# A change to a kernel

A Trainium2 kernel in Tile for eight cores. Each change is traced through the code before it is run; then its result is given, and at the end why.

## The inputs

From the reference program:

~~~python
kernel_name = 'mk_sandwich_d1_jaxref_r8_7b3f67'
_drawn_inputs = setup_float32
def setup_float32(seed: int=0):
    np.random.seed(seed)
    _w = jnp.asarray
    def _L0_attn_setup():
        import jax, jax.numpy as jnp
        import numpy as np
        B, S, D, H, HD = (2, 256, 128, 16, 64)
        key = jax.random.key(0)
        ks = jax.random.split(key, 5)
        sc = 1.0 / np.sqrt(D)
        return {'x': jax.random.normal(ks[0], (B, S, D), jnp.float32), 'Wq': jax.random.normal(ks[1], (D, H, HD), jnp.float32) * sc, 'bq': jnp.zeros((H, HD), jnp.float32), 'Wk': jax.random.normal(ks[2], (D, H, HD), jnp.float32) * sc, 'bk': jnp.zeros((H, HD), jnp.float32), 'Wv': jax.random.normal(ks[3], (D, H, HD), jnp.float32) * sc, 'bv': jnp.zeros((H, HD), jnp.float32), 'Wo': jax.random.normal(ks[4], (H, HD, D), jnp.float32) * (1.0 / np.sqrt(H * HD)), 'bo': jnp.zeros((D,), jnp.float32)}
    _L0_attn_in = _L0_attn_setup()
    def _L0_ffn_setup():
        import jax, jax.numpy as jnp
        import numpy as np
        D_MODEL, D_FF, RANK = (128, 512, 32)
        B, S = (4, 512)
        key = jax.random.key(0)
        ks = jax.random.split(key, 7)
        return {'x': jax.random.normal(ks[0], (B, S, D_MODEL), dtype=jnp.float32), 'U1': jax.random.normal(ks[1], (D_MODEL, RANK), dtype=jnp.float32) * 0.02, 'V1': jax.random.normal(ks[2], (RANK, D_FF), dtype=jnp.float32) * 0.02, 'b1': jnp.zeros((D_FF,), dtype=jnp.float32), 'U2': jax.random.normal(ks[3], (D_FF, RANK), dtype=jnp.float32) * 0.02, 'V2': jax.random.normal(ks[4], (RANK, D_MODEL), dtype=jnp.float32) * 0.02, 'b2': jnp.zeros((D_MODEL,), dtype=jnp.float32)}
    _L0_ffn_in = _L0_ffn_setup()
    _d = {'L0_attn_x': _L0_attn_in['x'], 'L0_attn_Wq': _L0_attn_in['Wq'], 'L0_attn_bq': _L0_attn_in['bq'], 'L0_attn_Wk': _L0_attn_in['Wk'], 'L0_attn_bk': _L0_attn_in['bk'], 'L0_attn_Wv': _L0_attn_in['Wv'], 'L0_attn_bv': _L0_attn_in['bv'], 'L0_attn_Wo': _L0_attn_in['Wo'], 'L0_attn_bo': _L0_attn_in['bo'], 'L0_ffn_U1': _L0_ffn_in['U1'], 'L0_ffn_V1': _L0_ffn_in['V1'], 'L0_ffn_b1': _L0_ffn_in['b1'], 'L0_ffn_U2': _L0_ffn_in['U2'], 'L0_ffn_V2': _L0_ffn_in['V2'], 'L0_ffn_b2': _L0_ffn_in['b2']}
    _x0 = _d['L0_attn_x']
    _d['L0_attn_x'] = jax.random.normal(jax.random.fold_in(jax.random.key(0), 1), (2, 2048, 128), dtype=_x0.dtype)
    del _x0
    return _d
def setup_float32(seed=0):
    import zlib
    import numpy as np
    out = dict(_drawn_inputs(seed))
    spreads = {'L0_attn_bq': (0.0, 0.269),
     'L0_attn_bk': (0.0, 0.8),
     'L0_attn_bv': (0.0, 0.1),
     'L0_attn_bo': (0.0, 0.1),
     'L0_ffn_b1': (0.0, 0.408),
     'L0_ffn_b2': (0.0, 0.1)}
    factors = {'L0_ffn_U1': 8.0, 'L0_ffn_V1': 8.0, 'L0_ffn_U2': 3.36, 'L0_ffn_V2': 2.795}
    for name, (base, spread) in spreads.items():
        noise = np.random.default_rng([zlib.crc32(name.encode()), seed]).standard_normal(out[name].shape)
        drawn = base * np.exp(spread * noise) if base else spread * noise
        out[name] = jnp.asarray(drawn.astype(out[name].dtype))
    for name, factor in factors.items():
        out[name] = (out[name] * factor).astype(out[name].dtype)
    return out
def setup_inputs():
    return {k: jnp.asarray(v).astype(jnp.bfloat16) for k, v in setup_float32(0).items()}
~~~

## The kernel

This version passes the check below. Parts that the changes do not touch are left out, as marked.

~~~python
import concourse.bass as bass
import concourse.tile as tile
from concourse import mybir
from concourse.masks import make_identity
F32 = mybir.dt.float32
BF16 = mybir.dt.bfloat16
I32 = mybir.dt.int32
OP = mybir.AluOpType
AF = mybir.ActivationFunctionType
AX = mybir.AxisListType
EPS = 1e-5
NB, S, D, H, HD, FF = 2, 2048, 128, 16, 64, 512
QB = 512
NT = S // QB
KT = S // 128
NCH = NB * NT
NF = NCH // 2
WPACK = 3 * 128 + 16
DEN_MAX = 1e28
def input_shard_spec():
    heads = ("core_a", "core_b", "hbm")
    return {
        "L0_attn_Wq": (None, heads, None),
        "L0_attn_Wk": (None, heads, None),
        "L0_attn_Wv": (None, heads, None),
        "L0_attn_bq": (heads, None),
        "L0_attn_bk": (heads, None),
        "L0_attn_bv": (heads, None),
    }
class Kernel:
    def __init__(self, tc, ins, out):
        self.tc, self.nc, self.ins, self.out = tc, tc.nc, ins, out
    def build(self):
        tc = self.tc
        with (
            tc.sbuf_pool(name="consts", bufs=1) as self.const,
            tc.sbuf_pool(name="acts", bufs=1) as self.acts,
            tc.sbuf_pool(name="work", bufs=2) as self.work,
            tc.sbuf_pool(name="small", bufs=3) as self.small,
            tc.psum_pool(name="ps_s", bufs=2) as self.ps_s,
            tc.psum_pool(name="ps_acc", bufs=1) as self.ps_acc,
            tc.psum_pool(name="ps_m", bufs=2) as self.ps_m,
        ):
            with (
                tc.sbuf_pool(name="pp", bufs=24) as self.pp,
                tc.sbuf_pool(name="tree", bufs=14) as self.tree,
                tc.manual_schedule(),
            ):
                self.attention()
            with tc.sbuf_pool(name="exact", bufs=1) as self.acts:
                self.fallback()
    def load_x(self, eng, b, g):
        t = self.const.tile([128, 4, D], BF16, name=f"xg{b}_{g}")
        eng.dma_start(
            out=t[:], in_=self.ins["L0_attn_x"][b, g * QB : (g + 1) * QB, :].rearrange("(p n) d -> p n d", n=4)
        )
        self.xg[b, g] = t
    def load_first(self):
        nc, const, ins = self.nc, self.const, self.ins
        self.xg, self.w, self.bqk = {}, {}, {}
        def weight(eng, nm):
            wt = const.tile([128, 128], BF16, name=f"w{nm}")
            eng.dma_start(out=wt[:], in_=ins["L0_attn_W" + nm].rearrange("d h k -> d (h k)"))
            self.w[nm] = wt
        def bias(eng, nm):
            bt = const.tile([128, 1], BF16, name=f"b{nm}")
            eng.dma_start(out=bt[:], in_=ins["L0_attn_b" + nm].rearrange("h (k o) -> (h k) o", o=1))
            self.bqk[nm] = bt
# ... lines 69 to 76 left out
        self.bvb = const.tile([128, 128], BF16, name="bvb")
# ... lines 78 to 83 left out
        self.rows = const.tile([1, 128 + 128 + 512], BF16, name="rows")
# ... lines 85 to 87 left out
    def first_consts(self):
        nc, const = self.nc, self.const
        self.ident = const.tile([128, 128], BF16, name="ident")
        make_identity(nc, self.ident[:])
        self.nhalf = const.tile([128, 16], F32, name="nhalf")
        nc.gpsimd.memset(self.nhalf[:], -0.5)
        self.epsc = const.tile([128, 1], F32, name="epsc")
        nc.gpsimd.memset(self.epsc[:], EPS)
        self.ones = const.tile([1, 128], BF16, name="ones")
        nc.gpsimd.memset(self.ones[:], 1.0)
        self.onec = const.tile([128, 1], BF16, name="onec")
        nc.gpsimd.memset(self.onec[:], 1.0)
    def load_late(self):
        nc, const, ins = self.nc, self.const, self.ins
        q = nc.sync
        self.wo0 = const.tile([128, 8, D], BF16, name="wo0")
        q.dma_start(out=self.wo0[:], in_=ins["L0_attn_Wo"].rearrange("(r h) k m -> (h k) r m", h=2))
        q.dma_start(out=self.bo, in_=ins["L0_attn_bo"].rearrange("(o k) -> o k", o=1))
        q.dma_start(out=self.b2, in_=ins["L0_ffn_b2"].rearrange("(o k) -> o k", o=1))
        q.dma_start(out=self.b1, in_=ins["L0_ffn_b1"].rearrange("(o k) -> o k", o=1))
        self.b1c = const.tile([128, 4], BF16, name="b1c")
        q.dma_start(out=self.b1c[:], in_=ins["L0_ffn_b1"].rearrange("(f p) -> p f", p=128))
        self.u1 = const.tile([128, 32], BF16, name="u1")
        q.dma_start(out=self.u1[:], in_=ins["L0_ffn_U1"][:, :])
        self.v1 = const.tile([32, FF], BF16, name="v1")
        q.dma_start(out=self.v1[:], in_=ins["L0_ffn_V1"][:, :])
        self.u2 = const.tile([128, 4, 32], BF16, name="u2")
        q.dma_start(out=self.u2[:], in_=ins["L0_ffn_U2"].rearrange("(f p) r -> p f r", p=128))
        self.v20 = const.tile([32, D], BF16, name="v20")
        q.dma_start(out=self.v20[:], in_=ins["L0_ffn_V2"][:, :])
        pid = q.partition_id()
        xr = ins["L0_attn_x"].rearrange("b (t p s) d -> (b t) s p d", s=8, p=64)
        self.xo = const.tile([128, NF, D], BF16, name="xo")
        for ch in range(NCH):
            f, cc = divmod(ch, 2)
            q.dma_start(
                out=self.xo[cc * 64 : cc * 64 + 64, f, :],
                in_=xr[ch, bass.ds(pid, 1), :, :].rearrange("s p d -> (s p) d"),
            )
    UNIT = 0.93
    def grab(self):
        me = object()
        self.waitq.append(me)
        while not self.free_at or self.waitq[0] is not me or min(self.free_at) > self.now + 0.6:
            yield
        self.waitq.pop(0)
        self.free_at.remove(min(self.free_at))
    def pe(self, cost, ready=0.0):
        while ready > self.now + 0.6 or self.pe_used + cost > self.pe_room:
            yield
        self.pe_used += cost
        return self.now + 0.8 + self.pe_used
    def tick(self, n=1.0):
        self.now += n * self.UNIT
        self.turn = not self.turn
        self.pe_used, self.pe_room = 0.0, 0.58 if self.turn else 0.0
    def dv(self, cost, ready=0.0):
        while ready > max(self.qv, self.now) + 0.6 or self.qv > self.now + 1.3:
            yield
        self.qv = max(self.qv, self.now, ready) + cost
        return self.qv + 0.1
    def po(self, cost, ready=0.0):
        while ready > max(self.qg, self.now) + 0.3 or self.qg > self.now + 2.5:
            yield
        self.qg = max(self.qg, self.now, ready) + cost
        return self.qg + 0.1
    def until(self, ready):
        while ready > self.now:
            yield
    def drop(self):
        self.free_at.append(self.qv + 0.1)
    def mm_tile(self, shape, dtype, name):
        return self.ps_m.tile(shape, dtype, name=name, tag="m")
    def centred(self, src, shape, name):
        nc, const = self.nc, self.const
        dst = const.tile(shape, BF16, name=name)
        n = shape[1] if len(shape) == 3 else 1
        m = const.tile([shape[0], n, 1], F32, name=name + "m")
        s3 = src if len(shape) == 3 else src.unsqueeze(1)
        d3 = dst[:] if len(shape) == 3 else dst[:].unsqueeze(1)
        nc.vector.tensor_reduce(out=m[:, :, 0], in_=s3, op=OP.add, axis=AX.X)
        nc.vector.scalar_tensor_tensor(
            d3, m[:].broadcast_to([shape[0], n, D]), -1.0 / D, s3, OP.mult, OP.add
        )
        return dst
    def prep_weights(self):
        nc, const = self.nc, self.const
        yield from self.dv(2.5)
        self.wo = self.centred(self.wo0[:], [128, 8, D], "wo")
        yield
        yield from self.dv(1.8)
        self.v2 = self.centred(self.v20[:], [32, D], "v2")
        self.bo_c = self.centred(self.bo, [1, D], "boc")
        self.b2_c = self.centred(self.b2, [1, D], "b2c")
        yield from self.grab()
        t = yield from self.pe(0.28)
        ps = self.mm_tile([32, 5, 128], BF16, "pt")
        nc.tensor.transpose(ps[:, 0, :], self.u1[:], self.ident[:])
        for f in range(4):
            nc.tensor.transpose(ps[:, 1 + f, :], self.u2[:, f, :], self.ident[:])
        ut = const.tile([32, 5, 128], BF16, name="ut")
        t = yield from self.dv(0.65, t)
        nc.vector.tensor_copy(ut[:], ps[:])
        self.drop()
        yield from self.grab()
        t1 = yield from self.pe(0.28, t)
        self.w1 = const.tile([128, FF], BF16, name="w1")
        ps = self.mm_tile([128, FF], F32, "pw1")
        nc.tensor.matmul(ps[:], lhsT=ut[:, 0, :], rhs=self.v1[:], start=True, stop=True)
        yield from self.dv(0.65, t1)
        nc.vector.tensor_copy(self.w1[:], ps[:])
        self.drop()
        yield from self.grab()
        t = yield from self.pe(0.28, t)
        self.w2 = const.tile([128, 4, D], BF16, name="w2")
        ps = self.mm_tile([128, 4, D], F32, "pw2")
        for f in range(4):
            nc.tensor.matmul(ps[:, f, :], lhsT=ut[:, 1 + f, :], rhs=self.v2[:], start=True, stop=True)
        yield from self.dv(1.3, t)
        nc.vector.tensor_copy(self.w2[:], ps[:])
        self.w2h = const.tile([128, 4, D], BF16, name="w2h")
        nc.vector.tensor_scalar(self.w2h[:], ps[:], 0.5, None, OP.mult)
        self.drop()
    def norm_stats(self, srcs, parts, tag):
        nc, sm, v = self.nc, self.small, self.nc.vector
        n = len(srcs)
        st = sm.tile([128, n, 6], F32, name="st", tag="st" + tag)
        mv = sm.tile([128, n, 2], F32, name="mv", tag="mv" + tag)
        r = sm.tile([128, 2, n], F32, name="rs", tag="rs" + tag)
# ... lines 217 to 221 left out
        nc.gpsimd.tensor_tensor(r[:parts, 1, :], r[:parts, 0, :], self.nhalf[:parts, :n], OP.pow)
        return mv[:parts, :, 0], r[:parts, 1, :]
    def neg_shift(self, mean, r, tag):
        nb = self.small.tile([128, 4], F32, name="nb", tag="nb" + tag)
        n = mean.shape[-1]
        self.nc.vector.scalar_tensor_tensor(nb[:, :n], mean, -1.0, r, OP.mult, OP.mult)
        return nb
    def stats_only(self, b, g, ns, st):
        if st is None:
            st = self.small.tile([128, 4, 6], F32, name="st", tag="stx")
        for n in ns:
            self.nc.vector.bn_stats(st[:, n, :], self.xg[b, g][:, n, :])
        return st
    def stats_close(self, b, g, st):
        v = self.nc.vector
        mv = self.small.tile([128, 4, 2], F32, name="mv", tag="mvx")
        r = self.small.tile([128, 2, 4], F32, name="rs", tag="rsx")
        for n in range(4):
            v.bn_aggr(mv[:, n, :], st[:, n, :])
        v.tensor_scalar(r[:, 0, :], mv[:, :, 1], EPS, None, OP.add)
        self.nc.gpsimd.tensor_tensor(r[:, 1, :], r[:, 0, :], self.nhalf[:, :4], OP.pow)
        self.st[b, g] = mv[:, :, 0], r[:, 1, :]
    def stats4(self, b, g):
        st = self.stats_only(b, g, range(4), None)
        mv = self.small.tile([128, 4, 2], F32, name="mv", tag="mvx")
        for n in range(4):
            self.nc.vector.bn_aggr(mv[:, n, :], st[:, n, :])
        return mv
    def group_stats(self, b, g):
        xg = self.xg[b, g]
        self.st[b, g] = self.norm_stats([xg[:, n, :] for n in range(4)], 128, "x")
    def group_nb(self, b, g):
        self.nb[b, g] = self.neg_shift(*self.st[b, g], "x")
    def group_norm(self, b, g, eng, eng2=None):
        r, nb = self.st[b, g][1], self.nb[b, g]
        xn = self.work.tile([128, 4, D], BF16, name="xn", tag="xn", bufs=4)
        for n in range(4):
            (eng2 if eng2 and n < 2 else eng).tensor_scalar(
                xn[:, n, :], self.xg[b, g][:, n, :], r[:, n : n + 1], nb[:, n : n + 1], OP.mult, OP.add
            )
        self.xn[b, g] = xn
    def group_T(self, b, g):
        ps = self.mm_tile([128, 4, 128], BF16, "pxT")
        for n in range(4):
            self.nc.tensor.transpose(ps[:, n, :], self.xn[b, g][:, n, :], self.ident[:])
        return ps
    def group_T_evac(self, b, g, ps):
        dst = self.xnT[b][:, g * QB : (g + 1) * QB].rearrange("d (p n) -> d n p", n=4)
        self.nc.vector.tensor_copy(dst, ps[:])
    def proj_qk(self, b, g, nm):
        ps = self.mm_tile([128, QB], F32, "pqk")
        self.nc.tensor.matmul(
            ps[:], lhsT=self.w[nm][:], rhs=self.xnT[b][:, g * QB : (g + 1) * QB], start=True, stop=True
        )
        return ps
    def proj_qk_evac(self, b, g, nm, ps, on_act=False):
        dst = (self.qT if nm == "q" else self.kT)[b, g]
        self.ready.add((nm, b, g))
        if on_act:
            self.nc.scalar.activation(dst[:], ps[:], AF.Identity, bias=self.bqk[nm][:], scale=1.0)
        else:
            self.nc.vector.tensor_scalar(dst[:], ps[:], self.bqk[nm][:], None, OP.add)
    def proj_v(self, b, g):
        nc = self.nc
        ps = self.mm_tile([128, 4, 128], F32, "pv")
        for n in range(4):
            k = g * 4 + n
            nc.tensor.matmul(
                ps[:, n, :], lhsT=self.xnT[b][:, k * 128 : (k + 1) * 128], rhs=self.w["v"][:], start=True, stop=True
            )
        return ps
    def proj_v_evac(self, b, g, ps):
        self.nc.vector.tensor_tensor(
            self.vv[b, g][:], ps[:], self.bvb[:].unsqueeze(1).broadcast_to([128, 4, 128]), OP.add
        )
        self.ready.add(("v", b, g))
    def group(self, b, g, q_too=True):
        t = 2.4 if (b, g) == (0, 1) else 0.0
        if (b, g) not in self.st:
            t = yield from self.dv(1.35)
            self.group_stats(b, g)
            self.qg = max(self.qg, self.now, t) + 1.0
            t = self.qg + 0.1
        if (b, g) not in self.xn:
            t = yield from self.dv(0.1, t)
            self.group_nb(b, g)
            t = yield from self.po(1.7, t)
            self.group_norm(b, g, self.nc.gpsimd)
        yield from self.grab()
        t = yield from self.pe(0.28, t)
        ps = self.group_T(b, g)
        t = yield from self.dv(0.62, t)
        self.group_T_evac(b, g, ps)
        self.drop()
        yield from self.grab()
        tk = yield from self.pe(0.28, t)
        ps = self.proj_qk(b, g, "k")
        yield from self.dv(0.66, tk)
        self.proj_qk_evac(b, g, "k", ps)
        self.drop()
        yield from self.grab()
        tv = yield from self.pe(0.28, t)
        ps = self.proj_v(b, g)
        yield from self.dv(0.66, tv)
        self.proj_v_evac(b, g, ps)
        self.drop()
        if q_too:
            yield from self.group_q(b, g)
    def group_q(self, b, g):
        yield from self.grab()
        t = yield from self.pe(0.28)
        ps = self.proj_qk(b, g, "q")
        yield from self.dv(0.66, t)
        self.proj_qk_evac(b, g, "q", ps)
        self.drop()
    def qk_mm(self, s, ch, j, h, m):
        b, t = divmod(ch, NT)
# ... lines 339 to 341 left out
        self.nc.tensor.matmul(
            s[64 * m : 64 * m + 64, h, :],
            lhsT=k[hs, c0 : c0 + 64],
            rhs=self.qT[b, t][hs, :],
            start=True,
            stop=True,
            tile_position=(64 * h, 64 * m),
        )
    def av_mm(self, acc, ch, j, p, h, m):
        v = self.vv[ch // NT, j // 4]
        ms = slice(64 * m, 64 * m + 64)
        hs = slice(64 * h, 64 * h + 64)
        self.nc.tensor.matmul(
            acc[m][hs, :],
            lhsT=v[ms, j % 4, hs],
            rhs=p[ms, h, :],
            start=(j == 0),
            stop=(j == KT - (2 if ch == NCH - 1 and m == 0 else 1)),
            tile_position=(64 * m, 64 * h),
        )
    def av_last(self, acc, ch, j, p):
        v = self.vv[ch // NT, j // 4]
        for h in range(2):
            hs = slice(64 * h, 64 * h + 64)
            self.nc.tensor.matmul(
                acc[1][hs, :], lhsT=v[:, j % 4, hs], rhs=p[:, h, :], start=False, stop=True, tile_position=(0, 64 * h)
            )
    def av(self, acc, ch, j, p):
        for h in range(2):
            for m in range(2):
                self.av_mm(acc, ch, j, p, h, m)
    def den_mm(self, den, leaves, k):
        t, h = divmod(k, 2)
        n = len(leaves)
        for i, lf in enumerate(leaves):
            self.nc.tensor.matmul(
                den[:, k : k + 1],
                lhsT=lf[:, h, t * 128 : t * 128 + 128],
                rhs=self.onec[:],
                start=i == 0,
                stop=i == n - 1,
            )
    def scale_rows(self, ch, den):
        nc = self.nc
        rd = self.small.tile([128, 8], BF16, name="rd", tag="rd")
        with nc.allow_low_precision("softmax denominators feed a bf16 product"):
            nc.vector.reciprocal(rd[:], den[:])
        nc.vector.tensor_tensor(self.dens[:, ch, :], rd[:], den[:], OP.max)
        return rd
    def spread(self, rd):
        rb = self.mm_tile([128, 4, 128], F32, "rb")
        self.spread_to(rb, rd)
        return rb
    def spread_to(self, rb, rd):
        for k in range(8):
            t, h = divmod(k, 2)
            self.nc.tensor.matmul(
                rb[64 * h : 64 * h + 64, t, :],
                lhsT=rd[:, k : k + 1].broadcast_to([128, 64]),
                rhs=self.ident[:],
                start=True,
                stop=True,
                tile_position=(0, 64 * h),
            )
    def finish(self, ch, o, t_o):
        u0 = self.u
        while len(self.leaves[ch]) < 5:
            yield
        u1 = self.u
        yield from self.grab()
        den = self.mm_tile([128, 8], F32, "den")
        for t in range(4):
            for k in (2 * t, 2 * t + 1):
                e = yield from self.pe(0.14, self.leaf_at[ch])
                self.den_mm(den, self.leaves[ch], k)
        e = yield from self.dv(0.12, e)
        rd = self.scale_rows(ch, den)
        self.drop()
        yield from self.grab()
        e = yield from self.pe(0.28, e)
        rb = self.spread(rd)
        e = yield from self.dv(0.65, max(e, t_o))
        ot = self.scaled(rb, o)
        self.drop()
        yield from self.po(0.1, e)
        self.exchange(ch, ot)
        print("FIN", ch, u0, u1, self.u, round(self.now, 1), round(self.qv, 1), round(self.qg, 1))
        if ch % 2 == 1:
            yield from self.ffn(ch // 2, e + 2.5)
    def exchange(self, ch, ot):
        f, cc = divmod(ch, 2)
        sem = self.cc.sems[ch]
        self.cc.remote_dma_broadcast_einops(
            self.recv[f][:, :, cc * 64 : cc * 64 + 64], ot[:], remote_sem=sem, rearrange="R q S c -> S q R c"
        )
        self.cc.wait_inc(sem, 16, acquire=[self.recv[f][:, :, cc * 64 : cc * 64 + 64]])
    def rows_stats(self, src, ready):
        t = yield from self.dv(0.55, ready)
        res = self.norm_stats([src], 128, "f")
        self.qg = max(self.qg, self.now, t) + 0.55
        return res, self.qg + 0.1
    def ffn(self, f, t):
        nc = self.nc
# ... lines 445 to 449 left out
        y = self.mm_tile([n, D], F32, "y")
        nc.tensor.matmul(y[:], lhsT=self.ones[:, :n], rhs=self.bo_c[:], start=True, stop=False)
        for c in range(8):
            nc.tensor.matmul(y[:], lhsT=recv[:, c, :], rhs=self.wo[:, c, :], start=False, stop=(c == 7))
            if c == 3:
                t = yield from self.pe(0.3)
        (_, rs), t = yield from self.rows_stats(y[:], t)
        x1 = self.work.tile([128, D], F32, name="x1", tag="x1")
# ... lines 458 to 461 left out
        xn = self.work.tile([128, D], BF16, name="xn2", tag="xn2")
# ... lines 463 to 468 left out
        xnT = self.work.tile([128, n], BF16, name="xn2T", tag="xn2T")
# ... lines 470 to 474 left out
        for k in range(4):
            t1 = yield from self.pe(0.08, t)
            nc.tensor.matmul(u[:, k, :], lhsT=self.w1[:, k * 128 : k * 128 + 128], rhs=xnT[:], start=True, stop=True)
        uh = self.work.tile([128, 4, n], F32, name="uh", tag="uh")
        t = yield from self.dv(0.62, t1)
# ... lines 480 to 482 left out
        z = self.work.tile([128, 4, n], F32, name="z", tag="z")
# ... lines 484 to 488 left out
        nc.scalar.activation(z[:], z[:], AF.Tanh)
        self.now += 0.52
        gl = self.work.tile([128, 4, n], BF16, name="gl", tag="gl")
        t = yield from self.dv(0.62, self.now + 0.1)
        v.scalar_tensor_tensor(gl[:], z[:], 1.0, uh[:], OP.add, OP.mult)
        yield from self.grab()
        t = yield from self.pe(0.28, t)
        fp = self.mm_tile([n, D], F32, "fp")
        nc.tensor.matmul(fp[:], lhsT=self.ones[:, :n], rhs=self.b2_c[:], start=True, stop=False)
        for k in range(4):
            nc.tensor.matmul(fp[:], lhsT=gl[:, k, :], rhs=self.w2h[:, k, :], start=False, stop=(k == 3))
        (_, rs), t = yield from self.rows_stats(fp[:], t)
        fin = self.work.tile([128, D], BF16, name="fin", tag="fin")
        t = yield from self.dv(0.27, t)
        v.scalar_tensor_tensor(fin[:], fp[:], rs, x1[:], OP.mult, OP.add)
        self.drop()
        yield from self.po(0.1, t)
        self.gather(f, fin)
        print("FFN", f, self.u)
        yield from self.until(t + 3)
        self.store(f, nc.scalar if self.u == NCH * KT - 1 else nc.sync)
    def gather(self, f, fin):
        sem = self.cc.sems[NCH + f]
        self.cc.remote_dma_broadcast_einops(self.every[f][:], fin[:], remote_sem=sem, repeat="R p f -> S p R f")
        self.cc.wait_inc(sem, 16, acquire=[self.every[f][:]])
    def store(self, f, eng):
        b, t = divmod(2 * f, NT)
        eng.dma_start(
            out=self.out[b, t * QB : (t + 2) * QB, :].rearrange("(p s) d -> p s d", s=8), in_=self.every[f][:]
        )
    def scaled(self, rb, o):
        ot = self.work.tile([128, 8, 64], BF16, name="ot", tag="ot")
        self.nc.vector.tensor_tensor(
            ot[:].rearrange("p s c -> p c s"),
            rb[:, :, :].rearrange("p t (c s) -> p (t c) s", s=8),
            o[:].rearrange("p (c s) -> p c s", s=8),
            OP.mult,
        )
        return ot
    def heat(self, n):
        for _ in range(n):
            self.nc.tensor.matmul(self.hot, lhsT=self.warm[:, 0:128], rhs=self.warm[:], start=True, stop=True)
    def early_den(self):
        yield from self.grab()
        self.tden = self.mm_tile([128, 8], F32, "tden")[:, :]
        ch = NCH - 1
        for k in range(5):
            while len(self.leaves[ch]) <= k:
                yield
            yield from self.pe(0.2, self.leaf_at[ch])
            self.tail_den([self.leaves[ch][k]], first=(k == 0))
            self.tden_done = k + 1
    def tail_den(self, leaves, first=False, last=False):
        for i, lf in enumerate(leaves):
            for k in range(8):
                t, h = divmod(k, 2)
                self.nc.tensor.matmul(
                    self.tden[:, k : k + 1],
                    lhsT=lf[:, h, t * 128 : t * 128 + 128],
                    rhs=self.onec[:],
                    start=first and i == 0 and k == 0,
                    stop=last and i == len(leaves) - 1 and k == 7,
                )
    def background(self, tasks, t):
        while self.now < t:
            self.now += 0.3
            self.pe_used, self.pe_room = 0.0, 0.4
            self.step(tasks)
    def tail_stats(self, src):
        sm, v = self.small, self.nc.vector
        st = sm.tile([128, 1, 6], F32, name="st", tag="stf")
        mv = sm.tile([128, 1, 2], F32, name="mv", tag="mvf")
        r = sm.tile([128, 1], F32, name="rst", tag="rst")
        v.bn_stats(st[:, 0, :], src)
        v.bn_aggr(mv[:, 0, :], st[:, 0, :])
        self.nc.scalar.activation(r[:], mv[:, :, 1], AF.Sqrt, bias=self.epsc[:], scale=1.0)
        rr = sm.tile([128, 1], F32, name="rsr", tag="rsr")
        v.reciprocal(rr[:], r[:])
        return mv[:, :, 0], rr[:]
    def tail(self, acc, tasks):
        nc = self.nc
        v, g, te = nc.vector, nc.gpsimd, nc.tensor
        f, n = NF - 1, 128
        s0 = self.s0
        s1 = self.ps_s.tile([128, 2, QB], F32, name="s", tag="s")
        y, u = s0[:, 0, 0:128], s0[:, 1, :].rearrange("p (k n) -> p k n", k=4)
        fp, rb, self.hot = y, s1[:, 0, :].rearrange("p (t c) -> p t c", t=4), s1[:, 1, :]
        t0 = self.now + self.UNIT
        rd = self.small.tile([128, 8], BF16, name="rd", tag="rd")
        with nc.allow_low_precision("softmax denominators feed a bf16 product"):
            v.reciprocal(rd[:], self.tden)
        o = self.work.tile([128, QB], F32, name="o", tag="o")
        v.tensor_tensor(o[:], acc[1][:], self.a0[:], OP.add)
        self.spread_to(rb, rd)
        ot = self.scaled(rb, o)
        self.exchange(NCH - 1, ot)
        v.tensor_tensor(self.dens[:, NCH - 1, :], rd[:], self.tden, OP.max)
        te.matmul(y, lhsT=self.ones[:, :n], rhs=self.bo_c[:], start=True, stop=False)
        for k in range(4):
            te.matmul(
                u[:, k, :], lhsT=self.b1[:, k * 128 : k * 128 + 128], rhs=self.ones[:, :n], start=(k == 0), stop=False
            )
        self.heat(3)
        self.send_flags()
        self.qv = max(self.qv, t0 + 2.8)
        self.background(tasks, t0 + 3.0)
        nc.scalar.preload_act_table(AF.Sqrt)
        recv = self.recv[f]
        for c in range(8):
            te.matmul(y, lhsT=recv[:, c, :], rhs=self.wo[:, c, :], start=False, stop=(c == 7))
        _, rs = self.tail_stats(y)
        self.heat(3)
        x1 = self.work.tile([128, D], F32, name="x1", tag="x1")
# ... lines 602 to 605 left out
        xn = self.work.tile([128, D], BF16, name="xn2", tag="xn2")
# ... lines 607 to 609 left out
        xnT = self.work.tile([128, n], BF16, name="xn2T", tag="xn2T")
        v.tensor_copy(xnT[:], pt[:])
        for k in range(4):
            te.matmul(
                u[:, k, :], lhsT=self.w1[:, k * 128 : k * 128 + 128], rhs=xnT[:], start=False, stop=(k == 3)
            )
        te.matmul(fp, lhsT=self.ones[:, :n], rhs=self.b2_c[:], start=True, stop=False)
        self.background(tasks, t0 + 12.0)
        self.heat(1)
        gl = self.work.tile([128, 4, n], BF16, name="gl", tag="gl")
        nc.scalar.activation(gl[:], u, AF.Gelu_apprx_tanh)
        nc.scalar.preload_act_table(AF.Sqrt)
        for k in range(4):
            te.matmul(fp, lhsT=gl[:, k, :], rhs=self.w2[:, k, :], start=False, stop=(k == 3))
        _, rs = self.tail_stats(fp)
        fin = self.work.tile([128, D], BF16, name="fin", tag="fin")
        v.scalar_tensor_tensor(fin[:], fp, rs, x1[:], OP.mult, OP.add)
        self.gather(f, fin)
        while tasks:
            self.background(tasks, self.now + 0.1)
        self.store(f, nc.sync)
        self.count_flags()
    def send_weights(self):
        nc = self.nc
        self.bvc = self.const.tile([128, 1], BF16, name="bvc")
        nc.sync.dma_start(out=self.bvc[:], in_=self.ins["L0_attn_bv"].rearrange("h (k o) -> (h k) o", o=1))
        pack = self.const.tile([128, WPACK], BF16, name="pack")
        nc.gpsimd.memset(pack[:, 384:], 0.0)
# ... lines 638 to 644 left out
    def send_flags(self):
        nc = self.nc
        v = nc.vector
        ok = self.small.tile([128, NCH * 8], BF16, name="ok")
        v.tensor_scalar(ok[:], self.dens[:].rearrange("p c k -> p (c k)"), DEN_MAX, None, OP.is_le)
        okm = self.small.tile([128, 1], F32, name="okm")
        v.tensor_reduce(out=okm[:], in_=ok[:], op=OP.min, axis=AX.X)
        okw = self.small.tile([128, 16], BF16, name="okw")
        v.tensor_copy(okw[:], okm[:].broadcast_to([128, 16]))
        sem = self.cc.sems[NCH + NF + 1]
        self.cc.remote_dma_broadcast_einops(self.flags_all[:], okw[:], remote_sem=sem, repeat="R p f -> S p R f")
        self.cc.wait_inc(sem, 16, acquire=[self.flags_all[:]])
    def count_flags(self):
        nc = self.nc
        m = self.small.tile([128, 1], F32, name="okr")
        nc.vector.tensor_reduce(out=m[:], in_=self.flags_all[:], op=OP.min, axis=AX.XY)
        mb = self.small.tile([128, 1], BF16, name="okb")
        nc.vector.tensor_copy(mb[:], m[:])
        ps = self.mm_tile([1, 1], F32, "cnt")
        nc.tensor.matmul(ps[:], lhsT=mb[:], rhs=self.onec[:], start=True, stop=True)
        self.count = self.const.tile([1, 1], I32, name="count")
        nc.vector.tensor_copy(self.count[:], ps[:])
    def fallback(self):
        nc, tc = self.nc, self.tc
        good = nc.values_load(self.count[:], min_val=0, max_val=128)
        with tc.If(good < 128):
            self.exact()
    def exact(self):
        nc, tc, a = self.nc, self.tc, self.acts
        v, act, te = nc.vector, nc.scalar, nc.tensor
        xs = a.tile([128, S], BF16, name="xs")
        ws = a.tile([128, WPACK], BF16, name="ws")
        bias = a.tile([128, 4], F32, name="biasf")
        wos = a.tile([128, D], BF16, name="wos")
        qT = a.tile([128, S], BF16, name="qTe")
        kT = a.tile([128, S], BF16, name="kTe")
        vt = a.tile([128, KT, 128], BF16, name="vte")
        yacc = a.tile([128, NB * KT, D], F32, name="yacc")
        qz = [a.tile([128, 128], BF16, name=f"qz{h}") for h in range(2)]
        pe = a.tile([128, S], BF16, name="pex")
        pT = a.tile([128, KT, 128], BF16, name="pTe")
        oT = a.tile([128, 128], BF16, name="oTe")
        sml = a.tile([128, 8], F32, name="smle")
# ... lines 688 to 690 left out
        with tc.For_i(0, NB * 8, 1) as it:
# ... lines 692 to 696 left out
            for g in range(NT):
                for i, dst in enumerate((qT, kT)):
                    ps = self.mm_tile([128, QB], F32, "pe")
                    te.matmul(
                        ps[:], lhsT=ws[:, i * 128 : i * 128 + 128], rhs=xs[:, g * QB : (g + 1) * QB], start=True, stop=True
                    )
                    v.tensor_scalar(dst[:, g * QB : (g + 1) * QB], ps[:], bias[:, i : i + 1], None, OP.add)
                ps = self.mm_tile([128, 4, 128], F32, "pe")
                for n in range(4):
                    k = g * 4 + n
                    te.matmul(
                        ps[:, n, :], lhsT=xs[:, k * 128 : k * 128 + 128], rhs=ws[:, 256:384], start=True, stop=True
                    )
                v.tensor_copy(vt[:, g * 4 : g * 4 + 4, :], ps[:])
            with tc.For_i(0, KT, 1) as qt:
                for h in range(2):
                    hs = slice(64 * h, 64 * h + 64)
                    v.tensor_copy(qz[h][hs, :], qT[hs, bass.ds(qt * 128, 128)])
                    sc = [self.ps_s.tile([128, 2, QB], F32, name="s", tag="s") for _ in range(2)]
                    for g in range(NT):
                        te.matmul(
                            sc[g // 2][:, g % 2, :], lhsT=qz[h][:], rhs=kT[:, g * QB : (g + 1) * QB], start=True, stop=True
                        )
                    for i in range(2):
# ... lines 721 to 745 left out
                ps = self.mm_tile([128, D], F32, "pe")
                te.matmul(ps[:], lhsT=oT[:], rhs=wos[:], start=True, stop=True)
                row = yacc[:].rearrange("p t d -> p (t d)")[:, bass.ds((b * KT + qt) * D, D)]
                v.tensor_tensor(row, row, ps[:], OP.add)
        x_rows = self.ins["L0_attn_x"].rearrange("b s d -> (b s) d")
        out_rows = self.out.rearrange("b s d -> (b s) d")
        xt = a.tile([128, D], BF16, name="xte")
        yt = a.tile([128, D], F32, name="yte")
        x1 = a.tile([128, D], F32, name="x1e")
        xn = a.tile([128, D], BF16, name="xne")
        xnT = a.tile([128, D], BF16, name="xnTe")
        gl = a.tile([128, 4, 128], BF16, name="gle")
        fin = a.tile([128, D], BF16, name="fine")
        with tc.For_i(0, NB * KT, 1) as it:
            nc.sync.dma_start(out=xt[:], in_=x_rows[bass.ds(it * 128, 128), :])
            ps = self.mm_tile([128, D], F32, "pe")
            te.matmul(ps[:], lhsT=self.ones[:], rhs=self.bo_c[:], start=True, stop=True)
            v.tensor_tensor(yt[:], yacc[:].rearrange("p t d -> p (t d)")[:, bass.ds(it * D, D)], ps[:], OP.add)
            _, rs = self.norm_stats([yt[:]], 128, "f")
# ... lines 765 to 771 left out
            for k in range(4):
                ks = slice(k * 128, k * 128 + 128)
                te.matmul(ps[:, k, :], lhsT=self.b1[:, ks], rhs=self.ones[:], start=True, stop=False)
                te.matmul(ps[:, k, :], lhsT=self.w1[:, ks], rhs=xnT[:], start=False, stop=True)
            act.activation(gl[:], ps[:], AF.Gelu_apprx_tanh)
            ps = self.mm_tile([128, D], F32, "pe")
            te.matmul(ps[:], lhsT=self.ones[:], rhs=self.b2_c[:], start=True, stop=False)
            for k in range(4):
                te.matmul(ps[:], lhsT=gl[:, k, :], rhs=self.w2[:, k, :], start=False, stop=(k == 3))
            _, rs = self.norm_stats([ps[:]], 128, "f")
            v.scalar_tensor_tensor(fin[:], ps[:], rs, x1[:], OP.mult, OP.add)
            nc.sync.dma_start(out=out_rows[bass.ds(it * 128, 128), :], in_=fin[:])
    def attention(self):
        nc, tc, a = self.nc, self.tc, self.acts
        self.nb, self.st, self.xn, self.xnT, self.qT, self.kT, self.vv = {}, {}, {}, {}, {}, {}, {}
        self.xnT_all = a.tile([128, NB * S], BF16, name="xnT")
        self.w_all = a.tile([128, 8, WPACK], BF16, name="w_all")
        self.flags_all = a.tile([128, 8, 16], BF16, name="flags_all")
        self.dens = a.tile([128, NCH, 8], F32, name="dens")
        for b in range(NB):
            self.xnT[b] = self.xnT_all[:, b * S : (b + 1) * S]
            for g in range(NT):
                self.qT[b, g] = a.tile([128, QB], BF16, name=f"qT{b}_{g}")
                self.kT[b, g] = a.tile([128, QB], BF16, name=f"kT{b}_{g}")
                self.vv[b, g] = a.tile([128, 4, 128], BF16, name=f"v{b}_{g}")
        self.recv = [a.tile([128, 8, 128], BF16, name=f"recv{f}") for f in range(NF)]
        self.every = [a.tile([128, 8, D], BF16, name=f"every{f}") for f in range(NF)]
        self.waitq = []
        self.free_at = [0.0, 0.0]
        self.now, self.qv, self.qg = 0.0, 0.0, 0.0
        self.pe_used, self.pe_room, self.turn = 0.0, 0.0, False
        self.ready = set()
        self.load_first()
        self.first_consts()
        shared = [t[:] for t in self.recv + self.every + [self.w_all, self.flags_all]]
        with tc.collective(replica_groups=[list(range(8))], shared_outs=shared, sems=NCH + NF + 2) as self.cc:
            self.main_loop()
    def main_loop(self):
        nc = self.nc
        units = [(ch, j) for ch in range(NCH) for j in range(KT)]
        NU = len(units)
# ... lines 813 to 817 left out
        self.warm = self.const.tile([128, QB], BF16, name="warm")
        v.memset(self.warm[:], 0.0)
        wps = self.ps_acc.tile([128, QB], F32, name="acc0")
# ... lines 821 to 826 left out
        xn = self.work.tile([128, 4, D], BF16, name="xn", tag="xn", bufs=4)
        ps = self.mm_tile([128, 4, 128], BF16, "pxT")
        dst = self.xnT[0][:, 0:QB].rearrange("d (p n) -> d n p", n=4)
        for n in (0, 2, 1, 3):
            if n < 2:
                v.tensor_scalar(xn[:, n, :], self.xg[0, 0][:, n, :], r[:, n : n + 1], nb[:, n : n + 1], OP.mult, OP.add)
            else:
                act.activation(
                    xn[:, n, :], self.xg[0, 0][:, n, :], AF.Identity, bias=nb[:, n : n + 1], scale=r[:, n : n + 1]
# ... lines 836 to 845 left out
        v.tensor_scalar(kd[:, 0:256], pk[:, 0:256], self.bqk["k"][:], None, OP.add)
        self.proj_qk_evac(0, 0, "q", pq, on_act=True)
        v.tensor_scalar(kd[:, 256:512], pk[:, 256:512], self.bqk["k"][:], None, OP.add)
        self.ready.add(("k", 0, 0))
        self.heat(2)
        ss = {}
        for u in range(2):
            ss[u] = self.ps_s.tile([128, 2, QB], F32, name="s", tag="s")
# ... lines 854 to 860 left out
        self.group_T_evac(0, 1, px1)
        self.now, self.qv, self.qg = -self.UNIT, 2.0, 0.9
        hold = {}
        def dve(c):
            self.qv = max(self.qv, self.now + 0.9) + c
        def h_nb(g):
            self.group_nb(0, g)
            self.group_norm(0, g, nc.gpsimd)
            self.qg = max(self.qg, self.now) + 1.8
        def h_k(g):
            self.proj_qk_evac(0, g, "k", self.proj_qk(0, g, "k"))
            hold[g] = self.proj_v(0, g)
            dve(0.66)
        def h_v(g):
            self.proj_v_evac(0, g, hold[g])
            dve(0.6)
        def h_T(g):
            self.group_T_evac(0, g, self.group_T(0, g))
            dve(0.6)
        def h_s(g):
            self.group_stats(0, g)
            dve(1.2)
            self.qg = max(self.qg, self.qv) + 1.0
        hooks = {
            1: [(h_nb, 2)],
# ... lines 886 to 889 left out
            6: [(h_v, 2)],
            8: [(h_T, 3)],
            9: [(h_k, 3)],
            10: [(h_v, 3)],
            15: [(lambda _: self.send_weights(), 0)],
        }
        self.load_late()
        tasks = []
        starts = {}
        def at(u, gen):
            starts.setdefault(u, []).append(gen)
        at(11, self.group_q(0, 1))
        at(18, self.group_q(0, 2))
        at(30, self.group_q(0, 3))
        at(14, self.prep_weights())
        self.early = self.early_den()
        at(119, self.early)
        self.tden, self.tden_done = None, 0
        for g in range(4):
            at(24 + 8 * g, self.group(1, g))
        l1q, l2q = [], []
        nodes1 = {}
        def leaf(ch, t, ready):
            self.leaves[ch].append(t)
            self.leaf_at[ch] = max(self.leaf_at.get(ch, 0), ready)
        def tree_add(ch, i, p0, p1):
            t = self.tree.tile([128, 2, QB], BF16, name="t1", tag="t1", bufs=11)
            nc.vector.tensor_tensor(t[:], p0[:], p1[:], OP.add)
            self.qv = max(self.qv, self.now) + 0.61
            if ch == NCH - 1 and i >= 4:
                leaf(ch, t, self.qv + 0.1)
            elif i in (0, 2, 4):
                nodes1[ch, i] = t
            elif i in (1, 3, 5):
                l2q.append((self.qv + 0.1, ch, nodes1.pop((ch, i - 1)), t))
            else:
                leaf(ch, t, self.qv + 0.1)
        def tree_step(force=False):
            while l1q and (self.qv < self.now + 0.8 or len(l1q) > (8 if self.u < 20 else 3) or force):
                tree_add(*l1q.pop(0))
            while l2q and ((l2q[0][0] < max(self.qg, self.now) and self.qg < self.now + 0.7) or force):
                r, ch, t0, t1 = l2q.pop(0)
                t = self.tree.tile([128, 2, QB], BF16, name="t2", tag="t2", bufs=12)
                nc.gpsimd.tensor_tensor(t[:], t0[:], t1[:], OP.add)
                self.qg = max(self.qg, self.now, r) + 2.1
                leaf(ch, t, self.qg + 0.1)
        acc, prev, todo = None, None, []
        for u, (ch, j) in enumerate(units):
            self.u = u
            self.tick()
            if u >= NU - 2:
                self.pe_room = 0.6
            for fn, g in hooks.pop(u, []):
                fn(g)
            tasks[:0] = starts.pop(u, []) if u > 100 else []
            tasks += starts.pop(u, [])
            self.step(tasks)
            need = [("v", ch // NT, j // 4)]
            if u + 2 < NU:
                c2, j2 = units[u + 2]
                need += [("k", c2 // NT, j2 // 4), ("q", c2 // NT, c2 % NT)]
            while not self.ready.issuperset(need):
                self.late.append((u, [x for x in need if x not in self.ready]))
                self.tick(0.2)
                self.pe_room = 0.58
                self.step(tasks)
            if j == 0:
                last_acc = acc
                acc = [self.ps_acc.tile([128, QB], F32, name=f"acc{m}") for m in range(2)]
            p = self.pp.tile([128, 2, QB], BF16, name="p", tag="p")
            nc.scalar.activation(p[:], ss.pop(u)[:], AF.Exp, scale=0.125)
            nxt = None
            if u + 2 < NU:
                nxt = ss[u + 2] = self.ps_s.tile([128, 2, QB], F32, name="s", tag="s")
# ... lines 964 to 966 left out
            if u == NU - 1:
                self.av(*todo.pop(0))
                tree_step(True)
                print("LATE", self.late, "left", len(tasks))
                self.s0 = self.ps_s.tile([128, 2, QB], F32, name="s", tag="s")
                tasks = [t for t in tasks if t is not self.early]
                if self.tden is None:
                    self.tden = self.mm_tile([128, 8], F32, "tden")[:, :]
                self.tail_den(self.leaves[ch][self.tden_done :] + [prev], first=self.tden_done == 0)
                self.a0 = self.work.tile([128, QB], F32, name="a0", tag="a0")
                nc.vector.tensor_copy(self.a0[:], acc[0][:])
                self.qv = max(self.qv, self.now + 0.5) + 0.65
                self.tail_den([p], last=True)
                self.av_last(acc, ch, j, p)
                break
            todo.append((acc, ch, j, p))
            while len(todo) > 1 and (j != 1 or ch == 0):
                self.av(*todo.pop(0))
            if ch == NCH - 1 and j >= 14:
                pass
            elif j % 2 == 1:
                l1q.append((ch, j // 2, prev, p))
            prev = p
            if j == 0 and ch > 0:
                acc0 = last_acc
                a0 = self.work.tile([128, QB], F32, name="a0", tag="a0")
                nc.vector.tensor_copy(a0[:], acc0[0][:])
                o = self.work.tile([128, QB], F32, name="o", tag="o")
                nc.vector.tensor_tensor(o[:], acc0[1][:], a0[:], OP.add)
                self.qv = max(self.qv, self.now + self.UNIT + 0.6) + 1.25
                tasks.insert(0, self.finish(ch - 1, o, self.qv + 0.1))
            tree_step()
        self.tail(acc, tasks)
    def step(self, tasks):
        for gen in list(tasks):
            try:
                next(gen)
            except StopIteration:
                tasks.remove(gen)
def kernel(tc, ins, outs):
    Kernel(tc, ins, outs[0]).build()
~~~

## The check

Each version is built for the chip and then run in the instruction-level simulator with its race detector on. The run must end, and the outputs must be finite and agree with the reference within bounds. A version can fail by a data race, a semaphore race, a deadlock, NaN or inf, wrong values, a read of memory that it has not written, or a refusal by the build. The simulator fills memory that was never written with NaN and refuses most reads of bytes that still belong to an earlier tile. Tile gives a tile its slot at its first write; tiles of one tag take their slots in the order in which the code first writes them, while other ready work may be reordered; a deadlock over slots is found when the kernel is built. The race detector takes semaphore waits and drains, with what follows from them, as order. Queue order serves between TensorE's matmuls and transposes, except in the row-tile case below; on another engine it does not order a compute instruction's write after an earlier compute instruction's read, whatever the distance. It also counts as data races, when nothing orders them, two engines on one PSUM bank and 32-partition quadrant, reads included; two matmuls from different row tiles of one tiling mode into one bank and quadrant; and two Pool instructions in which different Q7 cores both read or both write the same 16 partitions, the cores being counted from each operand's start partition. A wait on an engine's compute instruction covers its earlier compute instructions. Most reads of SBUF or PSUM bytes last written under another tensor's name are refused, padding included.

## Change 1, to the kernel above

~~~diff
--- before.py
+++ after.py
@@ -27,6 +27,9 @@
         "L0_attn_bk": (heads, None),
         "L0_attn_bv": (heads, None),
     }
+class Task:
+    def __init__(self, due, gen):
+        self.due, self.gen = due, gen
 class Kernel:
     def __init__(self, tc, ins, out):
         self.tc, self.nc, self.ins, self.out = tc, tc.nc, ins, out
@@ -126,11 +129,11 @@
             )
     UNIT = 0.93
     def grab(self):
-        me = object()
+        me = self.cur
         self.waitq.append(me)
-        while not self.free_at or self.waitq[0] is not me or min(self.free_at) > self.now + 0.6:
+        while not self.free_at or min(self.waitq, key=lambda t: t.due) is not me or min(self.free_at) > self.now + 0.6:
             yield
-        self.waitq.pop(0)
+        self.waitq.remove(me)
         self.free_at.remove(min(self.free_at))
     def pe(self, cost, ready=0.0):
         while ready > self.now + 0.6 or self.pe_used + cost > self.pe_room:
@@ -140,7 +143,7 @@
     def tick(self, n=1.0):
         self.now += n * self.UNIT
         self.turn = not self.turn
-        self.pe_used, self.pe_room = 0.0, 0.58 if self.turn else 0.0
+        self.pe_used, self.pe_room = 0.0, 0.6 if self.turn else 0.0
     def dv(self, cost, ready=0.0):
         while ready > max(self.qv, self.now) + 0.6 or self.qv > self.now + 1.3:
             yield
@@ -326,6 +329,7 @@
         self.proj_v_evac(b, g, ps)
         self.drop()
         if q_too:
+            self.cur.due = 60 + 16 * g
             yield from self.group_q(b, g)
     def group_q(self, b, g):
         yield from self.grab()
@@ -427,6 +431,7 @@
         self.exchange(ch, ot)
         print("FIN", ch, u0, u1, self.u, round(self.now, 1), round(self.qv, 1), round(self.qg, 1))
         if ch % 2 == 1:
+            self.cur.due += 18
             yield from self.ffn(ch // 2, e + 2.5)
     def exchange(self, ch, ot):
         f, cc = divmod(ch, 2)
@@ -506,6 +511,8 @@
         self.gather(f, fin)
         print("FFN", f, self.u)
         yield from self.until(t + 3)
+        while self.hold:
+            yield
         self.store(f, nc.scalar if self.u == NCH * KT - 1 else nc.sync)
     def gather(self, f, fin):
         sem = self.cc.sems[NCH + f]
@@ -573,7 +580,7 @@
         s1 = self.ps_s.tile([128, 2, QB], F32, name="s", tag="s")
         y, u = s0[:, 0, 0:128], s0[:, 1, :].rearrange("p (k n) -> p k n", k=4)
         fp, rb, self.hot = y, s1[:, 0, :].rearrange("p (t c) -> p t c", t=4), s1[:, 1, :]
-        t0 = self.now + self.UNIT
+        t0, self.hold = self.now + self.UNIT, True
         rd = self.small.tile([128, 8], BF16, name="rd", tag="rd")
         with nc.allow_low_precision("softmax denominators feed a bf16 product"):
             v.reciprocal(rd[:], self.tden)
@@ -625,6 +632,7 @@
         fin = self.work.tile([128, D], BF16, name="fin", tag="fin")
         v.scalar_tensor_tensor(fin[:], fp, rs, x1[:], OP.mult, OP.add)
         self.gather(f, fin)
+        self.hold = False
         while tasks:
             self.background(tasks, self.now + 0.1)
         self.store(f, nc.sync)
@@ -796,7 +804,7 @@
                 self.vv[b, g] = a.tile([128, 4, 128], BF16, name=f"v{b}_{g}")
         self.recv = [a.tile([128, 8, 128], BF16, name=f"recv{f}") for f in range(NF)]
         self.every = [a.tile([128, 8, D], BF16, name=f"every{f}") for f in range(NF)]
-        self.waitq = []
+        self.waitq, self.hold = [], False
         self.free_at = [0.0, 0.0]
         self.now, self.qv, self.qg = 0.0, 0.0, 0.0
         self.pe_used, self.pe_room, self.turn = 0.0, 0.0, False
@@ -896,17 +904,18 @@
         self.load_late()
         tasks = []
         starts = {}
-        def at(u, gen):
-            starts.setdefault(u, []).append(gen)
-        at(11, self.group_q(0, 1))
-        at(18, self.group_q(0, 2))
-        at(30, self.group_q(0, 3))
-        at(14, self.prep_weights())
-        self.early = self.early_den()
-        at(119, self.early)
+        def at(u, due, gen):
+            task = Task(due, gen)
+            starts.setdefault(u, []).append(task)
+            return task
+        at(11, 12, self.group_q(0, 1))
+        at(18, 28, self.group_q(0, 2))
+        at(30, 44, self.group_q(0, 3))
+        at(14, 40, self.prep_weights())
+        self.early = at(117, 122, self.early_den())
         self.tden, self.tden_done = None, 0
         for g in range(4):
-            at(24 + 8 * g, self.group(1, g))
+            at(18 + 8 * g, 57 + 4 * g, self.group(1, g))
         l1q, l2q = [], []
         nodes1 = {}
         def leaf(ch, t, ready):
@@ -941,7 +950,6 @@
                 self.pe_room = 0.6
             for fn, g in hooks.pop(u, []):
                 fn(g)
-            tasks[:0] = starts.pop(u, []) if u > 100 else []
             tasks += starts.pop(u, [])
             self.step(tasks)
             need = [("v", ch // NT, j // 4)]
@@ -951,7 +959,7 @@
             while not self.ready.issuperset(need):
                 self.late.append((u, [x for x in need if x not in self.ready]))
                 self.tick(0.2)
-                self.pe_room = 0.58
+                self.pe_room = 0.6
                 self.step(tasks)
             if j == 0:
                 last_acc = acc
@@ -994,14 +1002,15 @@
                 o = self.work.tile([128, QB], F32, name="o", tag="o")
                 nc.vector.tensor_tensor(o[:], acc0[1][:], a0[:], OP.add)
                 self.qv = max(self.qv, self.now + self.UNIT + 0.6) + 1.25
-                tasks.insert(0, self.finish(ch - 1, o, self.qv + 0.1))
+                tasks.append(Task(16 * ch + 10, self.finish(ch - 1, o, self.qv + 0.1)))
             tree_step()
         self.tail(acc, tasks)
     def step(self, tasks):
-        for gen in list(tasks):
+        for task in sorted(tasks, key=lambda t: t.due):
+            self.cur = task
             try:
-                next(gen)
+                next(task.gen)
             except StopIteration:
-                tasks.remove(gen)
+                tasks.remove(task)
 def kernel(tc, ins, outs):
     Kernel(tc, ins, outs[0]).build()
~~~

### Trace

1. The diff in order.
 - `class Task` holds `due` and a generator.
 - `grab` enqueues `self.cur`, takes the lowest `due` instead of the queue head, and removes itself. It touches tag "m" in `ps_m` (2 slots).
 - `tick`: `pe_room` 0.58 becomes 0.6.
 - `group` sets `due = 60 + 16 * g` before `group_q`.
 - `finish` adds 18 to `due` before `ffn`.
 - `ffn` waits on `self.hold` before `store`, touching `every[f]` and `out`.
 - `tail` sets `hold` True at the start and False after `gather`.
 - `attention` initialises `hold`.
 - `at` takes a due; early moves from 119 to 117, and batch-1 groups from 24+8g to 18+8g.
 - The insertion at the front for u > 100 goes.
 - The late loop gets 0.6.
 - `finish` is appended with due 16ch+10.
 - `step` runs in order of due and sets `self.cur`.
 No new tile, semaphore or engine operand appears; emission order changes.

2. Names. `self.cur` is set in `step` before `next(task.gen)`, and `grab`, `group` and `finish` run only through `step`. Hooks call `mm_tile` directly, at u ≤ 10, and the first task starts at 11. `self.hold` is set in `attention` before `main_loop`; the local `hold = {}` is a different name. `self.early` is the Task that `at` returns, so `t is not self.early` still removes it. Every read has a setter.

3. Can three "m" tiles be live in program order, which would lock the slots? `free_at` starts with two entries; each `grab` removes one and each `drop`, placed after the last reader is emitted, adds one. `remove(me)` takes out the task whose turn it is, so one grab is one entry. In `prep_weights`: pt grab/drop, pw1 grab/drop, pw2 grab/drop. In `group`: pxT, k, v, q, each dropped before the next. In `finish`: den dropped after `scale_rows`, rb after `scaled`. `ffn` is partly unseen, but its slot handling is not in the diff. Only early keeps its slot, leaving one to circulate. No printed task needs two at once.

4. Can the priority queue stop for ever? The minimum of `waitq` must be a live task. Dues change only while the task itself runs, outside the queue. Two equal dues exist: `finish(6)` has 16*7+10 = 122 and early has 122; `min` returns the earlier in the list, one definite task. Holders advance because `tick` or `background` moves `now`. A `finish` waiting for five leaves does so before it queues. Early waiting for leaves holds one slot, and the other continues to turn over. In the late-ready loop no leaf is made, but the needed `group` requires only that other slot.

5. What if early is removed at u = 127 while still queued? Then its entry could be the minimum for ever, and `mm_tile` for tden would run without a grab. Early enters at 117, ten units earlier. The nearest smaller dues are `group_q(1,3)` at 108 and `finish(5)` at 106, both started long before (groups at 42, finish at 96). Only `finish(6)` ties, and `ffn(2)` at 106+18 = 124 ranks behind. Slots turn over every few units, so early obtains one, sooner than with a start at 119. Its minimum test also beats `ffn(2)`.

6. Rotating tags with the earlier groups. `xn` has 4 slots: (0,0) to (0,3) are transposed by the hook at 8, so (1,0) to (1,3) at 18, 26, 34 and 42 take the four freed slots even if no transpose is emitted between. `stx`, `mvx`, `rsx` and `nbx` have 3: the fourth group's statistics need (1,0)'s normalisation emitted, which comes before any grab and 24 units earlier; (1,0) also has the smaller due. `o` has 2: the one written at u = 48 needs `scaled` of `finish(0)`, due 26, emitted after u = 16. The tree leaves are freed by `den_mm`; finishes now rank ahead of groups of later due, so leaves are not held behind those.

7. Middle of the run. prep has due 40 and starts at 14; `ffn(0)` follows `finish(1)`, started at 32, with due 42+18 = 60. So `self.wo`, `w1` and `w2h` are produced by a higher-priority task with an 18-unit lead. Keys of (1,0) are due 57 and needed at u = 62; if late, the `need` loop holds the unit. The same covers q (1,1), due 76 and needed at 78. Reads of `kT`, `qT` and `vv` therefore stay behind their writers.

8. The end: must `finish(6)` have emitted its work before the tail reads it? `send_flags` reads `dens[:, 6, :]`, and `recv[3]` columns 0:64 come from `exchange(6)`. A late finish would mean reading unwritten bytes. It starts at 112 with its leaves a few units later. Eight `pe(0.14)` calls at four per 0.6 room on alternate ticks take about four units: roughly 117 to 122. In equal-due order it precedes early, since `sorted` is stable and it was appended first. Then `rb` takes a slot ahead of `ffn(2)`, and `scaled` and `exchange` follow. For `recv[3]` there are also ten background steps before its read. For `dens` the margin is several units. An estimate rather than a full simulation; left-out `ffn` lines decide how long its slot is held.

9. PE budget. Two `pe(0.3)` calls now fit 0.6; three of 0.2 exceed it in floating point, and the third yields to the next turn. That can alter emission order as well as time. `tail_den` still has `start` on the first matmul of early's first leaf and continues with `tden_done`; the tden bank belongs to one tile, so the clearing of written bits that the Trainium skill's PSUM page describes happens once there.

10. `hold`. `ffn(2)` may have gathered and then yields. `hold` becomes False after the last `gather`, ahead of `while tasks`, whose `background` advances `now`; the store is then emitted. `every[2]` is a separate tile from `every[3]`, with its own semaphore `sems[NCH + f]`, so a delayed read meets no overwrite. If `ffn(2)` still runs in the tail, `x1`, `xn2`, `gl` and `fin` have two slots: one for it, one for the tail.

11. Order of Pool and remote work. All cores build the same order, and `exchange` of both chunks precedes the `ffn` that reads them. The changed order keeps producer before consumer within each generator, and Tile emits the waits. No increment is added or shared.

12. Weighing: no certain fault was found. The riskiest access is the tail's read of `dens[:, 6, :]` and `recv[3]` after `finish(6)`; it closes on due 122, ahead of `ffn(2)` at 124, and on the start at 112. The next is the slot for tden, closed by the earlier start. The forecast is a pass, with the remaining risk in emission timing that would show as an unwritten read or a slot deadlock.

Verdict before the run: it passes the check (chance of passing: 85 in 100).

### Result

The version passed the check.

## Why change 1 passed

A near version deadlocked:

~~~text
concourse.bass_interp.DeadlockException: Deadlock detected!
Tile o_1560 (needed by I-1561, InstTensorTensor from kernel.py::998) is waiting for a slot of tag 'o' (without tag= or offset=, a tile's tag is its name) of pool 'work' (bufs=2); all of that tag's slots are held by o_1238, o_937.
Tile acc1_1546 (needed by I-1591, InstMatmult from kernel.py::354) is waiting for a slot of tag 'acc1' (without tag= or offset=, a tile's tag is its name) of pool 'ps_acc' (bufs=1); all of that tag's slots are held by acc1_1224.
If the tiles on a line above must be live at the same time, raise bufs= for their tag or give some of them another tag.
[cut]
~~~

From that version to this one (the hunks that bear on the fault; 2 others are left out):

~~~diff
--- before.py
+++ after.py
@@ -127,9 +130,9 @@
     UNIT = 0.93
     def grab(self):
-        me = object()
+        me = self.cur
         self.waitq.append(me)
-        while not self.free_at or self.waitq[0] is not me or min(self.free_at) > self.now + 0.6:
+        while not self.free_at or min(self.waitq, key=lambda t: t.due) is not me or min(self.free_at) > self.now + 0.6:
             yield
-        self.waitq.pop(0)
+        self.waitq.remove(me)
         self.free_at.remove(min(self.free_at))
     def pe(self, cost, ready=0.0):
@@ -327,4 +330,5 @@
         self.drop()
         if q_too:
+            self.cur.due = 60 + 16 * g
             yield from self.group_q(b, g)
     def group_q(self, b, g):
@@ -428,4 +432,5 @@
         print("FIN", ch, u0, u1, self.u, round(self.now, 1), round(self.qv, 1), round(self.qg, 1))
         if ch % 2 == 1:
+            self.cur.due += 18
             yield from self.ffn(ch // 2, e + 2.5)
     def exchange(self, ch, ot):
@@ -900,15 +905,16 @@
         tasks = []
         starts = {}
-        def at(u, gen):
-            starts.setdefault(u, []).append(gen)
-        at(11, self.group_q(0, 1))
-        at(18, self.group_q(0, 2))
-        at(30, self.group_q(0, 3))
-        at(14, self.prep_weights())
-        self.early = self.early_den()
-        at(119, self.early)
+        def at(u, due, gen):
+            task = Task(due, gen)
+            starts.setdefault(u, []).append(task)
+            return task
+        at(11, 12, self.group_q(0, 1))
+        at(18, 28, self.group_q(0, 2))
+        at(30, 44, self.group_q(0, 3))
+        at(14, 40, self.prep_weights())
+        self.early = at(117, 122, self.early_den())
         self.tden, self.tden_done = None, 0
         for g in range(4):
-            at(20 + 7 * g, self.group(1, g))
+            at(18 + 8 * g, 57 + 4 * g, self.group(1, g))
         l1q, l2q = [], []
         nodes1 = {}
@@ -998,13 +1003,14 @@
                 nc.vector.tensor_tensor(o[:], acc0[1][:], a0[:], OP.add)
                 self.qv = max(self.qv, self.now + self.UNIT + 0.6) + 1.25
-                tasks.insert(0, self.finish(ch - 1, o, self.qv + 0.1))
+                tasks.append(Task(16 * ch + 10, self.finish(ch - 1, o, self.qv + 0.1)))
             tree_step()
         self.tail(acc, tasks)
     def step(self, tasks):
-        for gen in list(tasks):
+        for task in sorted(tasks, key=lambda t: t.due):
+            self.cur = task
             try:
-                next(gen)
+                next(task.gen)
             except StopIteration:
-                tasks.remove(gen)
+                tasks.remove(task)
 def kernel(tc, ins, outs):
     Kernel(tc, ins, outs[0]).build()
~~~

The easiest place to break is the `o` tag of `work`: two slots, one taken at each chunk boundary, freed only after `finish` has emitted `ot = self.scaled(rb, o)`. The `o` written at u=48 therefore needs `finish(0)`'s, written at u=16, to be read by instructions emitted before it. The near version's message shows that order lost: `o_1560` waits while `o_1238` and `o_937` hold both slots. `acc1_1546` then waits for `acc1_1224`, because the blocked `InstTensorTensor`, at line 998 of the near version, is the `o` sum that reads the old accumulator.

There, `finish` was inserted first in the task list, but `grab` served `self.waitq[0]`, in arrival order. Groups starting at `20 + 7 * g` could thus be served before an older `finish`, which needs two grabs. Here `grab` takes the smallest `due`. `finish(0)` and `finish(1)` have 26 and 42, the groups 57, 61, 65 and 69. A group's `q` moves to `60 + 16 * g`, and `ffn` adds 18 to the `due` of its `finish`, so each ranks two behind a later `finish`: `q` of (1, g) behind `finish(2 + g)` at `58 + 16 * g`, and `ffn(f)` behind `finish(2f + 2)`. The group starts are not the cure: 18, 26, 34 and 42 are no later than 20, 27, 34 and 41, except the last, by one unit.

The rule on slots comes from the message and from Tile's first-write order, together with `tc.manual_schedule()`, under which each engine issues its instructions in the order written, so that `scaled` emitted behind the blocked `o` sum cannot run first. The message does not name chunks, so which three met is not shown. The earlier kernel also had the arrival queue and passed; its later starts, `24 + 8 * g`, are a likely reason, but no run shown isolates them.

On a chip. No chip run of this version is shown, and a pass in the simulator leaves that open.

The trace in hindsight. Step 6 decided it, in one sentence on `o`; it did not follow `acc1` or the other chunks.
Step 4 is false at "Two equal dues exist: `finish(6)` ... and early": there are three ties. `ffn(0)` and `group_q(1, 0)` share 60 (42+18), and `ffn(1)` and `group_q(1, 2)` share 92 (74+18). `min` resolves them the same way.
Step 8 is false at "ten background steps": from `now` to `t0 + 3.0` is 3.93, so 14 steps of 0.3, or 12 or 13 if `ffn`'s printed 0.52 advance falls there and cuts the loop short.
Step 8's timing of `finish(6)` was an estimate, and step 10's `ffn` tiles rest partly on left-out lines. The pass settles that `dens` and `recv` were written in time and that tden obtained a slot.

To carry over. When background tasks share rotating slots under `tc.manual_schedule()` and their start times or queue order change, check for each tag that the oldest tile's last reader is emitted before the write that needs its slot, and compare queue priority as well as list order.
